# A change to a kernel

A Trainium2 kernel in Tile for eight cores. Each change is traced through the code before it is run; then its result is given, and at the end why.

## The inputs

From the reference program:

~~~python
kernel_name = 'mk_adj_ffn_d1_adj_r2_7227b1'
~~~

The reference program's inputs, by name, type and shape, before any split over the cores:

~~~text
x: bfloat16 [1354, 256]
adj: bfloat16 [1354, 1354]
L0_gnn_Wq: bfloat16 [256, 256]
L0_gnn_bq: bfloat16 [256]
L0_gnn_Wk: bfloat16 [256, 256]
L0_gnn_bk: bfloat16 [256]
L0_gnn_Wv: bfloat16 [256, 256]
L0_gnn_bv: bfloat16 [256]
L0_ffn_router_w: bfloat16 [256, 8]
L0_ffn_router_b: bfloat16 [8]
L0_ffn_w1: bfloat16 [8, 256, 512]
L0_ffn_b1: bfloat16 [8, 512]
L0_ffn_wg: bfloat16 [8, 512, 512]
L0_ffn_bg: bfloat16 [8, 512]
L0_ffn_wv: bfloat16 [8, 512, 512]
L0_ffn_bv: bfloat16 [8, 512]
L0_ffn_w2: bfloat16 [8, 512, 256]
L0_ffn_b2: bfloat16 [8, 256]
~~~

## The kernel

This version passes the check below. Lines that stand in the diff are not repeated here, as marked.

~~~python
# ... lines 1 to 10 stand in the diff
N = 1354
# ... lines 12 to 26 stand in the diff
        s["L0_ffn_" + k] = (ALL8, None, None)
    for k in ("b1", "bg", "bv"):
        s["L0_ffn_" + k] = (ALL8, None)
    return s
# ... lines 31 to 42 stand in the diff
    xk = sb.tile([128, 11, D], BF, name="xk")
    xo = sb.tile([QP, 2, D], BF, name="xo")
    wq = sb.tile([128, 2, D], BF, name="wq")
    wk = sb.tile([128, 2, D], BF, name="wk")
# ... lines 47 to 210 stand in the diff
            S[qi][c] = s
            nc.tensor.matmul(s[:, :cw], lhsT=id2b[:QP, :QP], rhs=adj[:, qi, c0:c0 + cw], start=True, stop=False)
            for k in range(2):
                nc.tensor.matmul(s[:, :cw], lhsT=tT[:, k, qi * QP:(qi + 1) * QP], rhs=xT[:, k, c0:c0 + cw], start=False, stop=(k == 1))
            nc.vector.reduce_max(out=mx[:, qi, c:c + 1], in_=s[:, :cw], axis=AX.X)
# ... lines 216 to 350 stand in the diff
~~~

## The check

Each version is built for the chip and then run in the instruction-level simulator with its race detector on. The run must end, and the outputs must be finite and agree with the reference within bounds. A version can fail by a data race, a semaphore race, a deadlock, NaN or inf, wrong values, a read of memory that it has not written, or a refusal by the build. The simulator fills memory that was never written with NaN and refuses most reads of bytes that still belong to an earlier tile. Tile gives a tile its slot at its first write; tiles of one tag take their slots in the order in which the code first writes them, while other ready work may be reordered; a deadlock over slots is found when the kernel is built. The race detector takes semaphore waits and drains, with what follows from them, as order. Queue order serves between TensorE's matmuls and transposes, except in the row-tile case below; on another engine it does not order a compute instruction's write after an earlier compute instruction's read, whatever the distance. It also counts as data races, when nothing orders them, two engines on one PSUM bank and 32-partition quadrant, reads included; two matmuls from different row tiles of one tiling mode into one bank and quadrant; and two Pool instructions in which different Q7 cores both read or both write the same 16 partitions, the cores being counted from each operand's start partition. A wait on an engine's compute instruction covers its earlier compute instructions. Most reads of SBUF or PSUM bytes last written under another tensor's name are refused, padding included.

## Change 1, to the kernel above

~~~diff
--- before.py
+++ after.py
@@ -1,10 +1,9 @@
 import concourse.bass as bass
-import concourse.tile as tile
 from concourse import mybir
-from concourse.masks import make_identity
 BF = mybir.dt.bfloat16
 F16 = mybir.dt.float16
 F32 = mybir.dt.float32
+U32 = mybir.dt.uint32
 ALU = mybir.AluOpType
 ACT = mybir.ActivationFunctionType
 AX = mybir.AxisListType
@@ -12,15 +11,14 @@
 D = 256
 H = 512
 E = 8
-STEP = 169
-QP = 86
-QO = (0, 85)
+QP = 85
 NQ = 2 * QP
 KT = [(i * 128, min(128, N - i * 128)) for i in range(11)]
 CH = [(0, 512), (512, 512), (1024, 330)]
 KG = ((0, 4), (4, 8), (8, 11))
 ALL8 = ("core_a", "core_b", "hbm")
 FP = 1024 + 16
+LAG = 4
 def input_shard_spec():
     s = {}
     for k in ("w1", "wg", "wv"):
@@ -31,12 +29,13 @@
 def kernel(tc, ins, outs):
     nc = tc.nc
     groups = [list(range(8))]
-    with tc.sbuf_pool(name="sb", bufs=1) as sb, tc.psum_pool(name="ps", bufs=6) as pp, tc.psum_pool(name="py", bufs=1) as py:
+    with tc.sbuf_pool(name="sb", bufs=1) as sb, tc.psum_pool(name="ps", bufs=8) as pp:
         fall = [sb.tile([128, 8, FP], BF, name=f"fall{h}") for h in range(2)]
         finr = sb.tile([QP, 8, 2 * D], BF, name="finr")
         with tc.collective(replica_groups=groups, shared_outs=[fall[0][:], fall[1][:], finr[:]], sems=3) as cc:
-            body(nc, tc, cc, sb, pp, py, fall, finr, ins, outs)
-def body(nc, tc, cc, sb, pp, py, fall, finr, ins, outs):
+            with tc.manual_schedule():
+                body(nc, tc, cc, sb, pp, fall, finr, ins, outs)
+def body(nc, tc, cc, sb, pp, fall, finr, ins, outs):
     def psum(shape, dt, name):
         return pp.tile(shape, dt, name=name, tag="ps")
     x = ins["x"]
@@ -47,164 +46,239 @@
     wv_a = sb.tile([128, 2, D], BF, name="wva")
     adj = sb.tile([QP, 2, N], BF, name="adj")
     w1 = sb.tile([128, 2, H], BF, name="w1")
-    wg = sb.tile([128, 4, H], BF, name="wg")
-    wv = sb.tile([128, 4, H], BF, name="wv")
+    wg = [sb.tile([128, 4, D], BF, name=f"wg{h}") for h in range(2)]
+    wv = [sb.tile([128, 4, D], BF, name=f"wv{h}") for h in range(2)]
     w2 = sb.tile([128, 2, E, 2, D], BF, name="w2")
     rw = sb.tile([128, 2, E], BF, name="rw")
     rb = sb.tile([1, E], BF, name="rb")
     b2 = sb.tile([E, D], BF, name="b2")
     bvr = sb.tile([1, D], BF, name="bvr")
     brow = sb.tile([14, 128], BF, name="brow")
-    start = nc.gpsimd.snap(nc.gpsimd.partition_id() * STEP)
-    for qi in range(2):
-        nc.gpsimd.dma_start(out=xo[:, qi, :], in_=x[bass.ds(start + QO[qi], QP), :])
+    id32 = sb.tile([128, 128], F32, name="id32")
+    id16 = sb.tile([128, 128], F16, name="id16")
+    idb = sb.tile([128, 128], BF, name="idb")
+    id2b = sb.tile([128, 128], BF, name="id2b")
+    ones_b = sb.tile([1, 128], BF, name="ones_b")
+    ones_f = sb.tile([1, 128], F32, name="ones_f")
+    eps = sb.tile([128, 1], F32, name="eps")
+    mvo = sb.tile([QP, 2, 2], F32, name="mvo")
+    rso = sb.tile([QP, 2], F32, name="rso")
+    xqh = sb.tile([QP, 2, D], F16, name="xqh")
+    xqT = sb.tile([128, 2, NQ], F16, name="xqT")
+    m16 = sb.tile([128, 2, D], F16, name="m16")
+    bT = sb.tile([128, 14], BF, name="bT")
+    bqk = sb.tile([128, 2], F32, name="bqk")
+    tT = sb.tile([128, 2, NQ], F16, name="tT")
+    mvk = sb.tile([128, 11, 2], F32, name="mvk")
+    rsk = sb.tile([128, 11], F32, name="rsk")
+    nbk = sb.tile([128, 11], F32, name="nbk")
+    xh = sb.tile([128, 11, D], F16, name="xh")
+    xT = sb.tile([128, 2, N], F16, name="xT")
+    w1T = sb.tile([128, 4, D], BF, name="w1T")
+    fsend = [sb.tile([128, FP], BF, name=f"fsend{h}") for h in range(2)]
+    wvT = sb.tile([128, 2, D], F16, name="wvT")
+    xbv = sb.tile([QP, 2, D], F32, name="xbv")
+    rwf = sb.tile([128, 2, E], F32, name="rwf")
+    rbf = sb.tile([1, E], F32, name="rbf")
+    mx = sb.tile([QP, 2, 3], F32, name="mx")
+    nmx = sb.tile([QP, 2], F32, name="nmx")
+    zc = sb.tile([QP, 2, 3], F32, name="zc")
+    rz = sb.tile([QP, 2], F32, name="rz")
+    P = [sb.tile([QP, N], F16, name=f"P{qi}") for qi in range(2)]
+    PT = [sb.tile([128, 11, QP], F16, name=f"PT{qi}") for qi in range(2)]
+    OT = [sb.tile([128, 2, QP], F16, name=f"OT{qi}") for qi in range(2)]
+    x1 = sb.tile([QP, 2, D], F32, name="x1")
+    x2 = sb.tile([QP, 2, D], F32, name="x2")
+    x2Tb = sb.tile([128, 2, NQ], BF, name="x2Tb")
+    x2Tf = sb.tile([128, 2, NQ], F32, name="x2Tf")
+    mv2 = sb.tile([QP, 2, 2], F32, name="mv2")
+    rs2 = sb.tile([QP, 2], F32, name="rs2")
+    g16 = sb.tile([QP, 2, E], F16, name="g16")
+    gT = sb.tile([E, NQ], F16, name="gT")
+    gbc = sb.tile([128, E, NQ], BF, name="gbc")
+    a0 = sb.tile([128, 32, NQ], BF, name="a0")
+    a1 = sb.tile([128, 32, NQ], BF, name="a1")
     for (i0, i1) in ((0, 4), (4, 8), (8, 10)):
         nc.sync.dma_start(out=xk[:, i0:i1, :], in_=x[i0 * 128:i1 * 128, :].rearrange("(n p) d -> p n d", p=128))
     nc.sync.dma_start(out=xk[:74, 10, :], in_=x[1280:N, :])
     nc.scalar.dma_start(out=wq[:], in_=ins["L0_gnn_Wq"].rearrange("(k p) d -> p k d", p=128))
     nc.scalar.dma_start(out=wk[:], in_=ins["L0_gnn_Wk"].rearrange("(k p) d -> p k d", p=128))
+    nc.scalar.preload_act_table_set("natural_log_exp_and_others")
+    pid = nc.gpsimd.partition_id()
+    start = nc.gpsimd.snap(nc.s_assert_within(pid * NQ - ((pid + 1) // 8) * (8 * NQ - N), 0, N - NQ))
+    nc.gpsimd.dma_start(out=xo[:], in_=x[bass.ds(start, NQ), :].rearrange("(q p) d -> p q d", q=2))
     nc.sync.dma_start(out=w1[:], in_=ins["L0_ffn_w1"][0].rearrange("(k p) f -> p k f", p=128))
-    nc.sync.dma_start(out=wg[:], in_=ins["L0_ffn_wg"][0].rearrange("(k p) f -> p k f", p=128))
-    nc.sync.dma_start(out=wv[:], in_=ins["L0_ffn_wv"][0].rearrange("(k p) f -> p k f", p=128))
-    nc.gpsimd.dma_start(out=brow[0:2, :], in_=ins["L0_gnn_bq"].rearrange("(k p) -> k p", p=128))
+    wsrc = {k: ins["L0_ffn_" + k][0].rearrange("(k p) (h f) -> h p k f", p=128, h=2) for k in ("wg", "wv")}
+    nc.sync.dma_start(out=brow[0:2, :], in_=ins["L0_gnn_bq"].rearrange("(k p) -> k p", p=128))
+    nc.sync.dma_start(out=wg[0][:], in_=wsrc["wg"][0])
+    nc.sync.dma_start(out=wv[0][:], in_=wsrc["wv"][0])
     for j, k in enumerate(("b1", "bg", "bv")):
-        nc.gpsimd.dma_start(out=brow[2 + 4 * j:6 + 4 * j, :], in_=ins["L0_ffn_" + k].rearrange("a (k p) -> (a k) p", p=128))
-    for qi in range(2):
-        nc.gpsimd.dma_start(out=adj[:, qi, :], in_=ins["adj"][bass.ds(start + QO[qi], QP), :])
+        nc.sync.dma_start(out=brow[2 + 4 * j:6 + 4 * j, :], in_=ins["L0_ffn_" + k].rearrange("a (k p) -> (a k) p", p=128))
+    nc.sync.dma_start(out=wg[1][:], in_=wsrc["wg"][1])
+    nc.sync.dma_start(out=wv[1][:], in_=wsrc["wv"][1])
+    nc.gpsimd.memset(id32[:], 0.0)
+    nc.gpsimd.affine_select(out=id32[:], in_=id32[:], compare_op=ALU.not_equal, fill=1.0, base=0, pattern=[[-1, 128]], channel_multiplier=1)
+    nc.gpsimd.tensor_copy(id16[:], id32[:])
+    nc.gpsimd.dma_start(out=adj[:], in_=ins["adj"][bass.ds(start, NQ), :].rearrange("(q p) d -> p q d", q=2))
+    nc.vector.memset(ones_b[:], 1.0)
+    nc.vector.memset(ones_f[:], 1.0)
+    nc.vector.memset(eps[:], 1e-5)
+    nc.vector.memset(mvk[:, 10, :], 1.0)
     nc.sync.dma_start(out=wv_a[:], in_=ins["L0_gnn_Wv"].rearrange("(k p) d -> p k d", p=128))
     nc.sync.dma_start(out=bvr[:], in_=ins["L0_gnn_bv"][:].unsqueeze(0))
     nc.sync.dma_start(out=rw[:], in_=ins["L0_ffn_router_w"].rearrange("(k p) e -> p k e", p=128))
     nc.sync.dma_start(out=rb[:], in_=ins["L0_ffn_router_b"][:].unsqueeze(0))
     nc.sync.dma_start(out=b2[:], in_=ins["L0_ffn_b2"][:, :])
     w2v = ins["L0_ffn_w2"].rearrange("e (h k p) d -> h p e k d", p=128, k=2)
-    for h in range(2):
-        for ft in range(2):
-            nc.sync.dma_start(out=w2[:, h, :, ft, :], in_=w2v[h][:, :, ft, :])
-    id32 = sb.tile([128, 128], F32, name="id32")
-    make_identity(nc, id32[:])
-    id16 = sb.tile([128, 128], F16, name="id16")
-    idb = sb.tile([128, 128], BF, name="idb")
-    id2b = sb.tile([128, 128], BF, name="id2b")
-    nc.gpsimd.tensor_copy(id16[:], id32[:])
-    nc.gpsimd.tensor_copy(idb[:], id32[:])
-    nc.gpsimd.tensor_scalar(out=id2b[:], in0=id32[:], scalar1=2.0, scalar2=0.0, op0=ALU.mult, op1=ALU.add)
-    ones_b = sb.tile([1, 128], BF, name="ones_b")
-    nc.vector.memset(ones_b[:], 1.0)
-    ones_f = sb.tile([1, 128], F32, name="ones_f")
-    nc.vector.memset(ones_f[:], 1.0)
-    eps = sb.tile([128, 1], F32, name="eps")
-    nc.vector.memset(eps[:], 1e-5)
-    nc.scalar.preload_act_table_set("natural_log_exp_and_others")
+    for ft in range(2):
+        nc.sync.dma_start(out=w2[:, 0, :, ft, :], in_=w2v[0][:, :, ft, :])
     def rstd(out, var):
         p = out.shape[0]
         nc.scalar.activation(out, var, ACT.Ln, bias=eps[:p, :])
         nc.scalar.activation(out, out, ACT.Exp, scale=-0.5)
-    mvo = sb.tile([QP, 2, 2], F32, name="mvo")
-    rso = sb.tile([QP, 2], F32, name="rso")
-    xqh = sb.tile([QP, 2, D], F16, name="xqh")
-    xqT = sb.tile([128, 2, NQ], F16, name="xqT")
-    ps_q = psum([128, 2, NQ], F16, "ps_q")
-    for qi in range(2):
-        st = sb.tile([128, 6], F32, name="st_o", tag="st", bufs=6)
-        nc.vector.bn_stats(out=st[:QP, :], in_=xo[:, qi, :])
-        nc.vector.bn_aggr(out=mvo[:, qi, :], in_=st[:QP, :])
-    rstd(rso[:], mvo[:, :, 1])
-    for qi in range(2):
-        nc.vector.tensor_scalar(out=xqh[:, qi, :], in0=xo[:, qi, :], scalar1=mvo[:, qi, 0:1], scalar2=rso[:, qi:qi + 1], op0=ALU.subtract, op1=ALU.mult)
+    def bn(out, src):
+        p = src.shape[0]
+        st = sb.tile([128, 6], F32, name="st", tag="st", bufs=8)
+        nc.vector.bn_stats(out=st[:p, :], in_=src)
+        nc.vector.bn_aggr(out=out, in_=st[:p, :])
+    def key_stats(i):
+        p = KT[i][1]
+        bn(mvk[:p, i, :], xk[:p, i, :])
+    def key_stats_act(i):
+        p = KT[i][1]
+        scr = sb.tile([128, D], BF, name="scr", tag="scr", bufs=2)
+        nc.scalar.activation(scr[:p, :], xk[:p, i, :], ACT.Copy, scale=1.0 / D, accum_out=mvk[:p, i, 0:1])
+        nc.scalar.activation(scr[:p, :], xk[:p, i, :], ACT.Square, scale=1.0 / 16.0, accum_out=mvk[:p, i, 1:2])
+    def key_fix(i):
+        p = KT[i][1]
+        nc.vector.scalar_tensor_tensor(out=nbk[:p, i:i + 1], in0=mvk[:p, i, 0:1], scalar=-1.0, in1=mvk[:p, i, 0:1], op0=ALU.mult, op1=ALU.mult)
+        nc.vector.tensor_tensor(out=mvk[:p, i, 1:2], in0=mvk[:p, i, 1:2], in1=nbk[:p, i:i + 1], op=ALU.add)
+    def key_nb(g):
+        i0, i1 = KG[g]
+        nc.vector.scalar_tensor_tensor(out=nbk[:, i0:i1], in0=mvk[:, i0:i1, 0], scalar=-1.0, in1=rsk[:, i0:i1], op0=ALU.mult, op1=ALU.mult)
+    def key_norm(i, eng):
+        p = KT[i][1]
+        eng.tensor_scalar(out=xh[:p, i, :], in0=xk[:p, i, :], scalar1=rsk[:p, i:i + 1], scalar2=nbk[:p, i:i + 1], op0=ALU.mult, op1=ALU.add)
+    def key_rstd(g):
+        i0, i1 = KG[g]
+        rstd(rsk[:, i0:i1], mvk[:, i0:i1, 1])
+    ps_x = [None] * 3
+    def key_tr(i):
+        g = i // 4
+        k0, p = KT[i]
+        if ps_x[g] is None:
+            ps_x[g] = psum([128, 2, 512], F16, f"ps_x{g}")
         for k in range(2):
-            nc.tensor.transpose(ps_q[:, k, qi * QP:(qi + 1) * QP], xqh[:, qi, k * 128:(k + 1) * 128], id16[:QP, :QP])
+            nc.tensor.transpose(ps_x[g][:, k, k0 - g * 512:k0 - g * 512 + p], xh[:p, i, k * 128:(k + 1) * 128], id16[:p, :p])
+    def key_evac(g):
+        c0, cw = CH[g]
+        nc.scalar.copy(xT[:, :, c0:c0 + cw], ps_x[g][:, :, :cw])
     ps_m = psum([128, 2, D], F32, "ps_m")
     for dh in range(2):
         for ok in range(2):
             nc.tensor.matmul(ps_m[:, dh, :], lhsT=wq[:, ok, dh * 128:(dh + 1) * 128], rhs=wk[:, ok, :], start=(ok == 0), stop=(ok == 1))
-    m16 = sb.tile([128, 2, D], F16, name="m16")
+    for i in (0, 1, 2):
+        key_stats(i)
+    key_stats_act(3)
+    key_fix(3)
+    key_rstd(0)
+    for i in (4, 5):
+        key_stats(i)
+    key_nb(0)
+    key_norm(0, nc.vector)
+    key_norm(1, nc.gpsimd)
+    key_stats(6)
+    key_stats_act(7)
+    key_norm(2, nc.vector)
+    key_norm(3, nc.gpsimd)
+    nc.gpsimd.tensor_copy(idb[:], id32[:])
     nc.scalar.activation(m16[:], ps_m[:], ACT.Copy, scale=1.0 / 16.0)
+    for qi in range(2):
+        bn(mvo[:, qi, :], xo[:, qi, :])
+    key_fix(7)
+    rstd(rso[:], mvo[:, :, 1])
+    key_rstd(1)
+    for i in (8, 9):
+        key_stats(i)
+    for i in range(4):
+        key_tr(i)
+    for qi in range(2):
+        nc.vector.tensor_scalar(out=xqh[:, qi, :], in0=xo[:, qi, :], scalar1=mvo[:, qi, 0:1], scalar2=rso[:, qi:qi + 1], op0=ALU.subtract, op1=ALU.mult)
+    key_nb(1)
+    key_norm(4, nc.vector)
+    key_norm(5, nc.gpsimd)
+    key_stats(10)
+    key_norm(6, nc.vector)
+    key_norm(7, nc.gpsimd)
+    key_evac(0)
+    key_rstd(2)
+    ps_q = psum([128, 2, 2, QP + 1], F16, "ps_q")
+    for qi in range(2):
+        for k in range(2):
+            nc.tensor.transpose(ps_q[:, k, qi, :QP], xqh[:, qi, k * 128:(k + 1) * 128], id16[:QP, :QP])
+    nc.vector.tensor_copy(xqT[:].rearrange("p k (q t) -> p k q t", q=2), ps_q[:, :, :, :QP])
     ps_b = psum([128, 14], BF, "ps_b")
     nc.tensor.transpose(ps_b[:], brow[:], idb[:14, :14])
-    bT = sb.tile([128, 14], BF, name="bT")
     nc.scalar.copy(bT[:], ps_b[:])
+    ps_t = psum([128, 2, NQ], F32, "ps_t")
+    for dh in range(2):
+        for dk in range(2):
+            nc.tensor.matmul(ps_t[:, dh, :], lhsT=m16[:, dk, dh * 128:(dh + 1) * 128], rhs=xqT[:, dk, :], start=(dk == 0), stop=(dk == 1))
     ps_bq = psum([128, 2], F32, "ps_bq")
     for dh in range(2):
         for ok in range(2):
             nc.tensor.matmul(ps_bq[:, dh:dh + 1], lhsT=wk[:, ok, dh * 128:(dh + 1) * 128], rhs=bT[:, ok:ok + 1], start=(ok == 0), stop=(ok == 1))
-    bqk = sb.tile([128, 2], F32, name="bqk")
     nc.scalar.activation(bqk[:], ps_bq[:], ACT.Copy, scale=1.0 / 16.0)
-    nc.vector.tensor_copy(xqT[:], ps_q[:])
-    ps_t = psum([128, 2, NQ], F32, "ps_t")
-    for dh in range(2):
-        for dk in range(2):
-            nc.tensor.matmul(ps_t[:, dh, :], lhsT=m16[:, dk, dh * 128:(dh + 1) * 128], rhs=xqT[:, dk, :], start=(dk == 0), stop=(dk == 1))
-    tT = sb.tile([128, 2, NQ], F16, name="tT")
     for dh in range(2):
         nc.scalar.activation(tT[:, dh, :], ps_t[:, dh, :], ACT.Identity, bias=bqk[:, dh:dh + 1])
-    mvk = sb.tile([128, 11, 2], F32, name="mvk")
-    rsk = sb.tile([128, 11], F32, name="rsk")
-    nbk = sb.tile([128, 11], F32, name="nbk")
-    nc.vector.memset(mvk[:, 10, :], 1.0)
-    xh = sb.tile([128, 11, D], F16, name="xh")
-    xT = sb.tile([128, 2, N], F16, name="xT")
-    scr = sb.tile([128, D], BF, name="scr", tag="scr", bufs=2)
-    for gi, (i0, i1) in enumerate(KG):
-        for i in range(i0, i1):
-            k0, p = KT[i]
-            if i % 4 == 3:
-                nc.scalar.activation(scr[:p, :], xk[:p, i, :], ACT.Copy, scale=1.0 / D, accum_out=mvk[:p, i, 0:1])
-                nc.scalar.activation(scr[:p, :], xk[:p, i, :], ACT.Square, scale=1.0 / 16.0, accum_out=mvk[:p, i, 1:2])
-                nc.vector.scalar_tensor_tensor(out=nbk[:p, i:i + 1], in0=mvk[:p, i, 0:1], scalar=-1.0, in1=mvk[:p, i, 0:1], op0=ALU.mult, op1=ALU.mult)
-                nc.vector.tensor_tensor(out=mvk[:p, i, 1:2], in0=mvk[:p, i, 1:2], in1=nbk[:p, i:i + 1], op=ALU.add)
-            else:
-                st = sb.tile([128, 6], F32, name="st_k", tag="st", bufs=6)
-                nc.vector.bn_stats(out=st[:p, :], in_=xk[:p, i, :])
-                nc.vector.bn_aggr(out=mvk[:p, i, :], in_=st[:p, :])
-        rstd(rsk[:, i0:i1], mvk[:, i0:i1, 1])
-        nc.vector.scalar_tensor_tensor(out=nbk[:, i0:i1], in0=mvk[:, i0:i1, 0], scalar=-1.0, in1=rsk[:, i0:i1], op0=ALU.mult, op1=ALU.mult)
-        ps_x = psum([128, 2, 512], F16, "ps_x")
-        for i in range(i0, i1):
-            k0, p = KT[i]
-            if i % 2 == 0:
-                nc.vector.tensor_scalar(out=xh[:p, i, :], in0=xk[:p, i, :], scalar1=rsk[:p, i:i + 1], scalar2=nbk[:p, i:i + 1], op0=ALU.mult, op1=ALU.add)
-            else:
-                nc.gpsimd.tensor_scalar(out=xh[:p, i, :], in0=xk[:p, i, :], scalar1=rsk[:p, i:i + 1], scalar2=nbk[:p, i:i + 1], op0=ALU.mult, op1=ALU.add)
-            for k in range(2):
-                nc.tensor.transpose(ps_x[:, k, k0 - i0 * 128:k0 - i0 * 128 + p], xh[:p, i, k * 128:(k + 1) * 128], id16[:p, :p])
-        c0, cw = CH[gi]
-        nc.scalar.copy(xT[:, :, c0:c0 + cw], ps_x[:, :, :cw])
-    fsend = [sb.tile([128, FP], BF, name=f"fsend{h}") for h in range(2)]
     ps_w1 = psum([128, 4, D], BF, "ps_w1")
     for dk in range(2):
         for hk in range(4):
             nc.tensor.transpose(ps_w1[:, hk, dk * 128:(dk + 1) * 128], w1[:, dk, hk * 128:(hk + 1) * 128], idb[:])
-    w1T = sb.tile([128, 4, D], BF, name="w1T")
-    nc.scalar.copy(w1T[:], ps_w1[:])
-    ps_bf = psum([128, 8], F32, "ps_bf")
-    for h in range(2):
+    nc.vector.tensor_copy(w1T[:, 0:2, :], ps_w1[:, 0:2, :])
+    nc.scalar.copy(w1T[:, 2:4, :], ps_w1[:, 2:4, :])
+    for i in range(4, 8):
+        key_tr(i)
+    key_nb(2)
+    key_norm(8, nc.vector)
+    key_norm(9, nc.gpsimd)
+    key_norm(10, nc.vector)
+    key_evac(1)
+    nc.gpsimd.tensor_scalar(out=id2b[:], in0=id32[:], scalar1=2.0, scalar2=0.0, op0=ALU.mult, op1=ALU.add)
+    ps_bf = psum([128, 2, 4], F32, "ps_bf")
+    def fuse_bias(h):
         for j, w in enumerate((wg, wv)):
             for f2 in range(2):
-                ft = 2 * h + f2
-                col = 4 * h + 2 * j + f2
+                col = 2 * j + f2
                 for hk in range(4):
-                    nc.tensor.matmul(ps_bf[:, col:col + 1], lhsT=w[:, hk, ft * 128:(ft + 1) * 128], rhs=bT[:, 2 + hk:3 + hk], start=(hk == 0), stop=(hk == 3))
-    for h in range(2):
+                    nc.tensor.matmul(ps_bf[:, h, col:col + 1], lhsT=w[h][:, hk, f2 * 128:(f2 + 1) * 128], rhs=bT[:, 2 + hk:3 + hk], start=(hk == 0), stop=(hk == 3))
         bo = fsend[h][:, 1024:].bitcast(F32)
         for j in range(2):
-            nc.vector.tensor_tensor(out=bo[:, 2 * j:2 * j + 2], in0=ps_bf[:, 4 * h + 2 * j:4 * h + 2 * j + 2], in1=bT[:, 6 + 4 * j + 2 * h:8 + 4 * j + 2 * h], op=ALU.add)
-        nc.vector.memset(bo[:, 4:8], 0.0)
-    def fuse(h):
-        for dk in range(2):
-            ps_f = psum([128, 2, D], F32, "ps_f")
-            for j, w in enumerate((wg, wv)):
-                for hk in range(4):
-                    nc.tensor.matmul(ps_f[:, j, :], lhsT=w1T[:, hk, dk * 128:(dk + 1) * 128], rhs=w[:, hk, h * D:(h + 1) * D], start=(hk == 0), stop=(hk == 3))
-            nc.scalar.copy(fsend[h][:, dk * 512:(dk + 1) * 512], ps_f[:].rearrange("p j f -> p (j f)"))
-        inc = cc.remote_dma_broadcast_einops(fall[h][:].bitcast(mybir.dt.uint32), fsend[h][:].bitcast(mybir.dt.uint32), remote_sem=cc.sems[h], repeat="R p f -> S p R f")
+            nc.vector.tensor_tensor(out=bo[:, 2 * j:2 * j + 2], in0=ps_bf[:, h, 2 * j:2 * j + 2], in1=bT[:, 6 + 4 * j + 2 * h:8 + 4 * j + 2 * h], op=ALU.add)
+    def fuse(h, dk, eng):
+        ps_f = psum([128, 2, D], F32, "ps_f")
+        for j, w in enumerate((wg, wv)):
+            for hk in range(4):
+                nc.tensor.matmul(ps_f[:, j, :], lhsT=w1T[:, hk, dk * 128:(dk + 1) * 128], rhs=w[h][:, hk, :], start=(hk == 0), stop=(hk == 3))
+        dst = fsend[h][:, dk * 512:(dk + 1) * 512]
+        srcp = ps_f[:].rearrange("p j f -> p (j f)")
+        if eng is nc.scalar:
+            nc.scalar.copy(dst, srcp)
+        else:
+            eng.tensor_copy(dst, srcp)
+    def send(h):
+        inc = cc.remote_dma_broadcast_einops(fall[h][:].bitcast(U32), fsend[h][:].bitcast(U32), remote_sem=cc.sems[h], repeat="R p f -> S p R f")
         cc.wait_inc(cc.sems[h], inc, acquire=[fall[h][:]])
-    fuse(0)
+    for h in range(2):
+        nc.gpsimd.memset(fsend[h][:, 1024 + 8:], 0.0)
+    fuse(0, 0, nc.scalar)
+    for i in range(8, 11):
+        key_tr(i)
+    key_evac(2)
+    fuse(0, 1, nc.vector)
+    fuse_bias(0)
+    send(0)
     S = [[None] * 3, [None] * 3]
-    mx = sb.tile([QP, 2, 3], F32, name="mx")
-    nmx = sb.tile([QP, 2], F32, name="nmx")
-    zc = sb.tile([QP, 2, 3], F32, name="zc")
-    rz = sb.tile([QP, 2], F32, name="rz")
-    P = [sb.tile([QP, N], F16, name=f"P{qi}") for qi in range(2)]
     def scores(qi):
         for c, (c0, cw) in enumerate(CH):
             s = psum([QP, 512], F32, f"S{qi}{c}")
@@ -216,135 +290,170 @@
         nc.vector.tensor_reduce(out=nmx[:, qi:qi + 1], in_=mx[:, qi, :], axis=AX.X, op=ALU.max, negate=True)
         for c, (c0, cw) in enumerate(CH):
             nc.scalar.activation(P[qi][:, c0:c0 + cw], S[qi][c][:, :cw], ACT.Exp, bias=nmx[:, qi:qi + 1], accum_out=zc[:, qi, c:c + 1])
+    def p_tr(qi, g, eng):
+        i0, i1 = KG[g]
+        ps_p = psum([128, 4, QP + 1], F16, f"ps_p{qi}")
+        for i in range(i0, i1):
+            k0, kp = KT[i]
+            nc.tensor.transpose(ps_p[:kp, i - i0, :QP], P[qi][:, k0:k0 + kp], id16[:QP, :QP])
+        if g < 2:
+            eng.tensor_copy(PT[qi][:, i0:i1, :], ps_p[:, :i1 - i0, :QP])
+        else:
+            eng.tensor_copy(PT[qi][:, 8:10, :], ps_p[:, 0:2, :QP])
+            eng.tensor_copy(PT[qi][:74, 10, :], ps_p[:74, 2, :QP])
+    def pv(qi):
+        ps_o = psum([128, 2, QP], F32, f"ps_o{qi}")
+        for dh in range(2):
+            for i in range(11):
+                k0, kp = KT[i]
+                nc.tensor.matmul(ps_o[:, dh, :], lhsT=xh[:kp, i, dh * 128:(dh + 1) * 128], rhs=PT[qi][:kp, i, :], start=(i == 0), stop=(i == 10))
+        nc.vector.tensor_copy(OT[qi][:], ps_o[:])
+    def zsum(qi):
         nc.vector.reduce_sum(out=rz[:, qi:qi + 1], in_=zc[:, qi, :], axis=AX.X)
         nc.vector.reciprocal(rz[:, qi:qi + 1], rz[:, qi:qi + 1])
+    def project(qi):
+        ps_a = psum([QP, D], F32, f"ps_a{qi}")
+        for dh in range(2):
+            nc.tensor.matmul(ps_a[:], lhsT=OT[qi][:, dh, :], rhs=wvT[:, dh, :], start=(dh == 0), stop=(dh == 1))
+        nc.vector.scalar_tensor_tensor(out=x1[:, qi, :], in0=ps_a[:], scalar=rz[:, qi:qi + 1], in1=xbv[:, qi, :], op0=ALU.mult, op1=ALU.add)
+        bn(mv2[:, qi, :], x1[:, qi, :])
+        rstd(rs2[:, qi:qi + 1], mv2[:, qi, 1:2])
+    def norm2(qi):
+        nc.vector.tensor_scalar(out=x2[:, qi, :], in0=x1[:, qi, :], scalar1=mv2[:, qi, 0:1], scalar2=rs2[:, qi:qi + 1], op0=ALU.subtract, op1=ALU.mult)
+    def turn2(qi):
+        q0 = qi * QP
+        ps_2 = psum([128, 2, QP], F32, f"ps_2{qi}")
+        for k in range(2):
+            nc.tensor.transpose(ps_2[:, k, :], x2[:, qi, k * 128:(k + 1) * 128], id32[:QP, :QP])
+        nc.scalar.copy(x2Tf[:, :, q0:q0 + QP], ps_2[:])
+        nc.vector.tensor_copy(x2Tb[:, :, q0:q0 + QP], ps_2[:])
+    yacc = [None, None]
+    def residual(qi):
+        for dt in range(2):
+            nc.tensor.matmul(yacc[dt][:, qi * QP:(qi + 1) * QP], lhsT=x1[:, qi, dt * 128:(dt + 1) * 128], rhs=id32[:QP, :QP], start=(qi == 0), stop=False)
+    m8 = [sb.tile([QP, 8], F32, name=f"m8{qi}") for qi in range(2)]
+    ng = [sb.tile([QP, 1], F32, name=f"ng{qi}") for qi in range(2)]
+    zz = [sb.tile([QP, 1], F32, name=f"zz{qi}") for qi in range(2)]
+    ee = [sb.tile([QP, E], F32, name=f"ee{qi}") for qi in range(2)]
+    gg = [sb.tile([QP, E], F32, name=f"gg{qi}") for qi in range(2)]
+    ps_r = [None, None]
+    def route_a(qi):
+        q0 = qi * QP
+        ps_r[qi] = psum([QP, E], F32, f"ps_r{qi}")
+        nc.tensor.matmul(ps_r[qi][:], lhsT=ones_f[:, :QP], rhs=rbf[:], start=True, stop=False)
+        for k in range(2):
+            nc.tensor.matmul(ps_r[qi][:], lhsT=x2Tf[:, k, q0:q0 + QP], rhs=rwf[:, k, :], start=False, stop=(k == 1))
+        nc.vector.max(out=m8[qi][:], in_=ps_r[qi][:])
+        nc.vector.tensor_scalar(out=ng[qi][:], in0=m8[qi][:, 0:1], scalar1=-1.0, scalar2=None, op0=ALU.mult)
+        nc.scalar.activation(ee[qi][:], ps_r[qi][:], ACT.Exp, bias=ng[qi][:], accum_out=zz[qi][:])
+    def route_b(qi):
+        nc.vector.reciprocal(zz[qi][:], zz[qi][:])
+        nc.vector.scalar_tensor_tensor(out=gg[qi][:], in0=ps_r[qi][:], scalar=m8[qi][:, 1:2], in1=ee[qi][:], op0=ALU.is_ge, op1=ALU.mult)
+        nc.vector.tensor_scalar(out=g16[:, qi, :], in0=gg[qi][:], scalar1=zz[qi][:], scalar2=None, op0=ALU.mult)
     scores(0)
+    nc.gpsimd.tensor_copy(rwf[:], rw[:])
+    nc.gpsimd.tensor_copy(rbf[:], rb[:])
     scores(1)
+    ps_bv = psum([128, D], F32, "ps_bv")
+    nc.tensor.matmul(ps_bv[:QP, :], lhsT=ones_b[:, :QP], rhs=bvr[:], start=True, stop=True)
+    p_tr(0, 0, nc.vector)
+    p_tr(0, 1, nc.vector)
+    p_tr(0, 2, nc.vector)
+    fuse(1, 0, nc.scalar)
+    pv(0)
+    zsum(0)
     ps_wv = psum([128, 2, D], BF, "ps_wv")
     for ok in range(2):
         for dh in range(2):
             nc.tensor.transpose(ps_wv[:, dh, ok * 128:(ok + 1) * 128], wv_a[:, ok, dh * 128:(dh + 1) * 128], idb[:])
-    wvT = sb.tile([128, 2, D], F16, name="wvT")
     nc.scalar.copy(wvT[:], ps_wv[:])
-    ps_bv = psum([128, D], F32, "ps_bv")
-    nc.tensor.matmul(ps_bv[:QP, :], lhsT=ones_b[:, :QP], rhs=bvr[:], start=True, stop=True)
-    xbv = sb.tile([QP, 2, D], F32, name="xbv")
     for qi in range(2):
         nc.vector.tensor_tensor(out=xbv[:, qi, :], in0=ps_bv[:QP, :], in1=xo[:, qi, :], op=ALU.add)
-    rwf = sb.tile([128, 2, E], F32, name="rwf")
-    nc.gpsimd.tensor_copy(rwf[:], rw[:])
-    rbf = sb.tile([1, E], F32, name="rbf")
-    nc.gpsimd.tensor_copy(rbf[:], rb[:])
-    x1 = sb.tile([QP, 2, D], F32, name="x1")
-    x2 = sb.tile([QP, 2, D], F32, name="x2")
-    x2Tb = sb.tile([128, 2, NQ], BF, name="x2Tb")
-    x2Tf = sb.tile([128, 2, NQ], F32, name="x2Tf")
-    mv2 = sb.tile([QP, 2, 2], F32, name="mv2")
-    rs2 = sb.tile([QP, 2], F32, name="rs2")
-    g16 = sb.tile([QP, 2, E], F16, name="g16")
-    gT = sb.tile([E, NQ], F16, name="gT")
-    gbc = sb.tile([128, E, NQ], BF, name="gbc")
-    def attend(qi):
-        q0 = qi * QP
-        PT = sb.tile([128, 11, QP], F16, name=f"PT{qi}")
-        for (i0, i1) in KG:
-            ps_p = psum([128, 4, QP], F16, f"ps_p{qi}")
-            for i in range(i0, i1):
-                k0, kp = KT[i]
-                nc.tensor.transpose(ps_p[:kp, i - i0, :], P[qi][:, k0:k0 + kp], id16[:QP, :QP])
-            if i1 < 11:
-                nc.vector.tensor_copy(PT[:, i0:i1, :], ps_p[:, :i1 - i0, :])
-            else:
-                nc.vector.tensor_copy(PT[:, 8:10, :], ps_p[:, 0:2, :])
-                nc.vector.tensor_copy(PT[:74, 10, :], ps_p[:74, 2, :])
-        ps_o = psum([128, 2, QP], F32, f"ps_o{qi}")
-        for dh in range(2):
-            for i in range(11):
-                k0, kp = KT[i]
-                nc.tensor.matmul(ps_o[:, dh, :], lhsT=xh[:kp, i, dh * 128:(dh + 1) * 128], rhs=PT[:kp, i, :], start=(i == 0), stop=(i == 10))
-        OT = sb.tile([128, 2, QP], F16, name=f"OT{qi}")
-        nc.vector.tensor_copy(OT[:], ps_o[:])
-        ps_a = psum([QP, D], F32, f"ps_a{qi}")
-        for dh in range(2):
-            nc.tensor.matmul(ps_a[:], lhsT=OT[:, dh, :], rhs=wvT[:, dh, :], start=(dh == 0), stop=(dh == 1))
-        nc.vector.scalar_tensor_tensor(out=x1[:, qi, :], in0=ps_a[:], scalar=rz[:, qi:qi + 1], in1=xbv[:, qi, :], op0=ALU.mult, op1=ALU.add)
-        st = sb.tile([128, 6], F32, name="st2", tag="st", bufs=6)
-        nc.vector.bn_stats(out=st[:QP, :], in_=x1[:, qi, :])
-        nc.vector.bn_aggr(out=mv2[:, qi, :], in_=st[:QP, :])
-        rstd(rs2[:, qi:qi + 1], mv2[:, qi, 1:2])
-        nc.vector.tensor_scalar(out=x2[:, qi, :], in0=x1[:, qi, :], scalar1=mv2[:, qi, 0:1], scalar2=rs2[:, qi:qi + 1], op0=ALU.subtract, op1=ALU.mult)
-        ps_2 = psum([128, 2, QP], F32, f"ps_2{qi}")
-        for k in range(2):
-            nc.tensor.transpose(ps_2[:, k, :], x2[:, qi, k * 128:(k + 1) * 128], id32[:QP, :QP])
-        nc.vector.tensor_copy(x2Tb[:, :, q0:q0 + QP], ps_2[:])
-        nc.scalar.copy(x2Tf[:, :, q0:q0 + QP], ps_2[:])
-    def route(qi):
-        q0 = qi * QP
-        ps_r = psum([QP, E], F32, f"ps_r{qi}")
-        nc.tensor.matmul(ps_r[:], lhsT=ones_f[:, :QP], rhs=rbf[:], start=True, stop=False)
-        for k in range(2):
-            nc.tensor.matmul(ps_r[:], lhsT=x2Tf[:, k, q0:q0 + QP], rhs=rwf[:, k, :], start=False, stop=(k == 1))
-        m8 = sb.tile([QP, 8], F32, name=f"m8{qi}")
-        ng = sb.tile([QP, 1], F32, name=f"ng{qi}")
-        zz = sb.tile([QP, 1], F32, name=f"zz{qi}")
-        ee = sb.tile([QP, E], F32, name=f"ee{qi}")
-        gg = sb.tile([QP, E], F32, name=f"gg{qi}")
-        nc.vector.max(out=m8[:], in_=ps_r[:])
-        nc.vector.tensor_scalar(out=ng[:], in0=m8[:, 0:1], scalar1=-1.0, scalar2=None, op0=ALU.mult)
-        nc.scalar.activation(ee[:], ps_r[:], ACT.Exp, bias=ng[:], accum_out=zz[:])
-        nc.vector.reciprocal(zz[:], zz[:])
-        nc.vector.scalar_tensor_tensor(out=gg[:], in0=ps_r[:], scalar=m8[:, 1:2], in1=ee[:], op0=ALU.is_ge, op1=ALU.mult)
-        nc.vector.tensor_scalar(out=g16[:, qi, :], in0=gg[:], scalar1=zz[:], scalar2=None, op0=ALU.mult)
-    attend(0)
-    fuse(1)
-    attend(1)
-    route(0)
-    route(1)
-    for e2 in range(4):
+    p_tr(1, 0, nc.vector)
+    p_tr(1, 1, nc.vector)
+    p_tr(1, 2, nc.vector)
+    project(0)
+    fuse(1, 1, nc.scalar)
+    fuse_bias(1)
+    norm2(0)
+    pv(1)
+    zsum(1)
+    send(1)
+    for ft in range(2):
+        nc.gpsimd.dma_start(out=w2[:, 1, :, ft, :], in_=w2v[1][:, :, ft, :])
+    yacc[0] = psum([128, NQ], F32, "yacc0")
+    yacc[1] = psum([128, NQ], F32, "yacc1")
+    turn2(0)
+    project(1)
+    residual(0)
+    route_a(0)
+    norm2(1)
+    route_b(0)
+    residual(1)
+    turn2(1)
+    route_a(1)
+    route_b(1)
+    nc.scalar.preload_act_table(ACT.Silu)
+    def gates(e2, eng):
         ps_gb = psum([128, 2, NQ], F32, "ps_gb")
         for j in range(2):
             for qi in range(2):
                 nc.tensor.matmul(ps_gb[:, j, qi * QP:(qi + 1) * QP], lhsT=g16[:, qi, 2 * e2 + j:2 * e2 + j + 1].to_broadcast([QP, 128]), rhs=id16[:QP, :QP], start=True, stop=True)
-        nc.scalar.copy(gbc[:, 2 * e2:2 * e2 + 2, :], ps_gb[:])
-    ps_g = psum([E, NQ], F16, "ps_g")
-    for qi in range(2):
-        nc.tensor.transpose(ps_g[:, qi * QP:(qi + 1) * QP], g16[:, qi, :], id16[:QP, :QP])
-    nc.scalar.copy(gT[:], ps_g[:])
-    yacc = [py.tile([128, NQ], F32, name=f"yacc{dt}") for dt in range(2)]
-    a0 = sb.tile([128, 32, NQ], BF, name="a0")
-    a1 = sb.tile([128, 32, NQ], BF, name="a1")
-    for h in range(2):
-        for e in range(8):
-            bias = fall[h][:, e, 1024:].bitcast(F32)
-            for f2 in range(2):
-                s = 16 * h + 2 * e + f2
-                gv = psum([128, 2, NQ], F32, "gv")
-                for j in range(2):
-                    for k in range(2):
-                        c0 = k * 512 + j * 256 + f2 * 128
-                        nc.tensor.matmul(gv[:, j, :], lhsT=fall[h][:, e, c0:c0 + 128], rhs=x2Tb[:, k, :], start=(k == 0), stop=(k == 1))
-                sg = sb.tile([128, NQ], BF, name="sg", tag="sg", bufs=4)
-                nc.scalar.activation(sg[:], gv[:, 0, :], ACT.Silu, bias=bias[:, f2:f2 + 1])
-                nc.vector.scalar_tensor_tensor(out=a0[:, s, :], in0=gv[:, 1, :], scalar=bias[:, 2 + f2:3 + f2], in1=sg[:], op0=ALU.add, op1=ALU.mult)
-                eng = nc.gpsimd if f2 else nc.vector
-                eng.tensor_tensor(out=a1[:, s, :], in0=a0[:, s, :], in1=gbc[:, e, :], op=ALU.mult)
-                for dt in range(2):
-                    nc.tensor.matmul(yacc[dt][:], lhsT=w2[:, h, e, f2, dt * 128:(dt + 1) * 128], rhs=a1[:, s, :], start=(s == 0), stop=False)
-    for dt in range(2):
-        nc.tensor.matmul(yacc[dt][:], lhsT=b2[:, dt * 128:(dt + 1) * 128], rhs=gT[:], start=False, stop=True)
-    yT = sb.tile([128, 2, NQ], F32, name="yT")
+        if eng is nc.scalar:
+            nc.scalar.copy(gbc[:, 2 * e2:2 * e2 + 2, :], ps_gb[:])
+        else:
+            eng.tensor_copy(gbc[:, 2 * e2:2 * e2 + 2, :], ps_gb[:])
+    def gated_bias():
+        ps_g = psum([E, 2, QP + 1], F16, "ps_g")
+        for qi in range(2):
+            nc.tensor.transpose(ps_g[:, qi, :QP], g16[:, qi, :], id16[:QP, :QP])
+        nc.vector.tensor_copy(gT[:].rearrange("p (q t) -> p q t", q=2), ps_g[:, :, :QP])
+        for dt in range(2):
+            nc.tensor.matmul(yacc[dt][:], lhsT=b2[:, dt * 128:(dt + 1) * 128], rhs=gT[:], start=False, stop=False)
+    GATES = {1: (0, nc.vector), 2: (1, nc.scalar), 5: (2, nc.vector), 8: (3, nc.scalar)}
+    def second(s):
+        h, e, f2 = s // 16, (s % 16) // 2, s % 2
+        for dt in range(2):
+            nc.tensor.matmul(yacc[dt][:], lhsT=w2[:, h, e, f2, dt * 128:(dt + 1) * 128], rhs=a1[:, s, :], start=False, stop=(s == 31))
+    for s in range(32):
+        h, e, f2 = s // 16, (s % 16) // 2, s % 2
+        bias = fall[h][:, e, 1024:].bitcast(F32)
+        gv = psum([128, 2, NQ], F32, "gv")
+        for j in range(2):
+            for k in range(2):
+                c0 = k * 512 + j * 256 + f2 * 128
+                nc.tensor.matmul(gv[:, j, :], lhsT=fall[h][:, e, c0:c0 + 128], rhs=x2Tb[:, k, :], start=(k == 0), stop=(k == 1))
+        if s in GATES:
+            gates(*GATES[s])
+        if s == 3:
+            gated_bias()
+        sg = sb.tile([128, NQ], BF, name="sg", tag="sg", bufs=4)
+        nc.scalar.activation(sg[:], gv[:, 0, :], ACT.Silu, bias=bias[:, f2:f2 + 1])
+        nc.vector.scalar_tensor_tensor(out=a0[:, s, :], in0=gv[:, 1, :], scalar=bias[:, 2 + f2:3 + f2], in1=sg[:], op0=ALU.add, op1=ALU.mult)
+        eng = nc.vector if s % 3 == 0 or s >= 30 else nc.gpsimd
+        eng.tensor_tensor(out=a1[:, s, :], in0=a0[:, s, :], in1=gbc[:, e, :], op=ALU.mult)
+        if s >= LAG:
+            second(s - LAG)
+    for s in range(32 - LAG, 32):
+        second(s)
+    yT = sb.tile([128, 2, NQ], BF, name="yT")
     nc.vector.tensor_copy(yT[:, 0, :], yacc[0][:])
     nc.scalar.copy(yT[:, 1, :], yacc[1][:])
     fin = sb.tile([QP, 2, D], BF, name="fin")
     for qi in range(2):
-        ps_y = psum([QP, 2, 128], F32, f"ps_y{qi}")
+        ps_y = psum([QP, D], BF, f"ps_y{qi}")
         for dt in range(2):
-            nc.tensor.transpose(ps_y[:, dt, :], yT[:, dt, qi * QP:(qi + 1) * QP], id32[:])
-        nc.vector.tensor_tensor(out=fin[:, qi, :], in0=ps_y[:].rearrange("p a b -> p (a b)"), in1=x1[:, qi, :], op=ALU.add)
+            nc.tensor.transpose(ps_y[:, dt * 128:(dt + 1) * 128], yT[:, dt, qi * QP:(qi + 1) * QP], idb[:])
+        if qi == 0:
+            nc.vector.tensor_copy(fin[:, qi, :], ps_y[:])
+        else:
+            nc.scalar.copy(fin[:, qi, :], ps_y[:])
     inc = cc.remote_dma_broadcast_einops(finr[:], fin[:].rearrange("p a b -> p (a b)"), remote_sem=cc.sems[2], repeat="R p f -> S p R f")
     cc.wait_inc(cc.sems[2], inc, acquire=[finr[:]])
+    lap = 8 * NQ - N
     fv = finr[:].rearrange("p r (q d) -> p r q d", q=2)
-    ov = outs[0][0:STEP * 8, :].rearrange("(r t) d -> t r d", r=8)
-    nc.sync.dma_start(out=ov[0:QP], in_=fv[:, :, 0, :])
-    nc.scalar.dma_start(out=ov[QP:STEP], in_=fv[1:1 + STEP - QP, :, 1, :])
-    nc.sync.dma_start(out=outs[0][STEP * 8:N, :], in_=fv[QP - 2:QP, 7, 1, :])
+    ov = outs[0][0:NQ * 7, :].rearrange("(r q p) d -> q p r d", r=7, q=2)
+    nc.sync.dma_start(out=ov[0], in_=fv[:, 0:7, 0, :])
+    nc.scalar.dma_start(out=ov[1], in_=fv[:, 0:7, 1, :])
+    nc.sync.dma_start(out=outs[0][NQ * 7:N - QP, :], in_=fv[lap:, 7, 0, :])
+    nc.scalar.dma_start(out=outs[0][N - QP:N, :], in_=fv[:, 7, 1, :])
~~~

### Trace

1. Hunks in diff order.
 - Header: `make_identity` and `tile` imports go, `U32` comes, `QP = 85`, `QO` and `STEP` go, `LAG = 4`.
 - Pools: one PSUM pool, tag "ps", eight bufs; `body` runs under `tc.manual_schedule()`.
 - SBUF tiles hoisted; `wg` and `wv` split by half.
 - Loads: `start` recomputed, `xo` and `adj` loaded in one DMA each, biases moved to sync, second half of `w2` to gpsimd; identity built inline.
 - Keys: statistics, normalising, transposes and evacuation interleaved by hand.
 - Fusing and sending: `ps_bf` held across both halves, padding memset on gpsimd.
 - Attention and routing: split into `p_tr`, `pv`, `zsum`, `project`, `norm2`, `turn2`, `residual`, `route_a`, `route_b`.
 - Expert loop: `gates` driven by the table `GATES`, `gated_bias` at trip 3, second matmul lagging by 4.
 - Output: residual comes through `yacc`, `yT` is bf16, new output slices.

2. Row ranges. `start` is `pid * NQ - ((pid + 1) // 8) * (8 * NQ - N)` with NQ = 170 and 8·170 − 1354 = 6. Core 0 gets 0, core 3 gets 510, core 7 gets 1190 − 6 = 1184, and 1184 + 170 = 1354. The assertion's bound `N - NQ` is 1184, so the DMA stays inside x. The outputs: cores 0 to 6 cover 0..1189. `outs[0][NQ * 7:N - QP, :]` is 1190..1268, 79 rows, from `fv[6:, 7, 0, :]`, rows 6..84, which begin at 1184 + 6 = 1190. The last 85 rows are 1269..1353, from q = 1 of core 7, beginning at 1184 + 85. All agree.

3. Does the odd width 85 harm 2-byte transposes? The Trainium skill's PSUM page says such transposes write pairs as one word, with an odd count zeroing the half-word that follows. `ps_q`, `ps_p` and `ps_g` have runs of `QP + 1` = 86 elements, 172 bytes, a multiple of 4; the zero falls in column 85 of each run, which `:QP` never reads. The suspicion closes. `ps_y` uses 128-wide runs and `ps_2` is fp32.

4. Keys. Are the statistics of each group complete before its `key_rstd`? Group 0 has tiles 0, 1, 2 by `bn` and 3 by `key_stats_act` plus `key_fix(3)`, all before `key_rstd(0)`. Group 1 has 4, 5, 6 and `key_fix(7)` before `key_rstd(1)`. Group 2 has 8, 9 and then `key_stats(10)` before `key_rstd(2)`; rows 74..127 of tile 10 come from `nc.vector.memset(mvk[:, 10, :], 1.0)`. `key_tr(0..3)` follow norms 0..3, `key_tr(4..7)` follow norms 4..7, and `key_tr(8..10)` follow the last norms. Every read finds a writer.

5. PSUM slots. First writes run `ps_m`, `ps_x0`, `ps_q`, `ps_b`, `ps_t`, `ps_bq`, `ps_w1`, `ps_x1`, then `ps_f`, `ps_x2`, `ps_f`, `ps_bf`. Does the long life of `ps_bf`, until `fuse_bias(1)`, starve the scores? Six S tiles, `ps_bf` and `ps_bv` make eight. `p_tr(0, 0, …)` then needs a slot, and S00..S02 were released by the Exp instructions of `scores(0)`, already issued. Later `yacc` holds two and `gv` shares the remaining six; each `gv` is read by its own trip. With slots drawn from a free pool no cycle arises.

6. Accumulation in `yacc`. `residual(0)` has `start=(qi == 0)` true on columns 0..84, which clears the bits of the bank on all four quadrants; `residual(1)` has start False on 85..169, where bits are clear, so it overwrites. `gated_bias` and `second` then add, and s = 31 stops. The written-bit rule of that page makes these sums right.

7. `fsend` padding. `memset(fsend[h][:, 1024 + 8:], 0.0)` covers bf16 columns 1032..1039, and `bo[:, 0:4]` covers 1024..1031. With `dk` 0 and 1 covering 0..1023, the full 1040 columns are written before `send(h)`.

8. Expert loop, by hand. `GATES = {1: (0, nc.vector), 2: (1, nc.scalar), 5: (2, nc.vector), 8: (3, nc.scalar)}`; `gates(e2, …)` writes `gbc[:, 2 * e2:2 * e2 + 2, :]`, and is the only writer of `gbc`. Trip s reads `gbc[:, e, :]` with e = (s % 16) // 2.
 - s = 12: e = 6, written at s = 8. s = 8: e = 4, written at s = 5. s = 4: e = 2, written at s = 2. These close.
 - s = 0: e = 0. `if s in GATES` is false for 0. The trip goes on to `eng.tensor_tensor(out=a1[:, s, :], in0=a0[:, s, :], in1=gbc[:, e, :], op=ALU.mult)` with `eng` vector, because 0 % 3 == 0.
 - s = 1: `gates(0, nc.vector)` now writes `gbc[:, 0:2, :]`, after the read.

9. Does any line write `gbc` before trip 0? The hoisted line is only `sb.tile([128, E, NQ], BF, name="gbc")`, which writes nothing; the removed `for e2 in range(4)` block had filled all eight experts before the loop. Could the write be moved ahead? A later write in program order is ordered after an earlier read, and vector executes both in code order: the read at trip 0 and the copy at trip 1. So the read at s = 0 meets bytes that no instruction has written, and in fact a tile without any first write yet.

10. Remaining places. `gated_bias` at s = 3 reads `g16` and `b2`, both written. `second(s - LAG)` at s = 4 reads `a1[:, 0, :]`, written in trip 0 from the bad operand. `yT` and `idb` agree in bf16 for the last transposes.

11. Weighing. The only fault found is the first trip's read of `gbc`, certain on every schedule and on every core. If memory were read anyway it would give NaN, but the refusal of an unwritten read is met first. The forecast is a read of never-written memory.

Verdict before the run: it reads memory that it has not written, or goes out of bounds (chance of passing: 4 in 100).

### Result

The version read memory that it had not written, or went out of bounds.

~~~text
concourse.bass_interp.WorkerFailure: Worker process crashed during simulation: 1 (exit code 1), 2 (exit code 1), 3 (exit code 1), 4 (exit code 1), 5 (exit code 1), 6 (exit code 1), 7 (exit code 1), 8 (exit code 1)
Worker 1 raised RuntimeError: Attempt to read data for sbuf tensor gbc_170 (id: 71) accessed memory that's uninitialized
(The other workers' errors are in this exception's `raised`, and on stderr.)
~~~

## Trying a fix

Steps 8 and 9 found this fault. The refused `gbc_170` is the `gbc` tile, read at s = 0 for expert 0, while `GATES` runs `gates(0, nc.vector)` only at s = 1. The repair must write expert 0 before trip 0's multiply; key 0 does so.

~~~diff
--- before.py
+++ after.py
@@ -411,5 +411,5 @@
         for dt in range(2):
             nc.tensor.matmul(yacc[dt][:], lhsT=b2[:, dt * 128:(dt + 1) * 128], rhs=gT[:], start=False, stop=False)
-    GATES = {1: (0, nc.vector), 2: (1, nc.scalar), 5: (2, nc.vector), 8: (3, nc.scalar)}
+    GATES = {0: (0, nc.vector), 2: (1, nc.scalar), 5: (2, nc.vector), 8: (3, nc.scalar)}
     def second(s):
         h, e, f2 = s // 16, (s % 16) // 2, s % 2
~~~

With key 0, `gates(0, nc.vector)` writes `gbc[:, 0:2, :]` after the first `gv` matmuls and before the multiply of trip 0. Experts 2, 4 and 6 are first read at trips 4, 8 and 12, after trips 2, 5 and 8. `g16` is complete by then, and `ps_gb` adds no slot, only comes one trip earlier. What remains is a second fault in the later loop or the output, which the early stop would have hidden. Chance of passing: 88 in 100.

The patched version passed the check.

The pass confirms that `gbc` is written before its reads and that the rest of the version, output included, satisfies the check; the patched version was not run on a chip. The patch cures the fault. It gives up only the delay of the first `gates` call to trip 1; the later calls and the lag of four stay. No other place calls for mending. The change's other hunks passed together, so none is proven alone.

## Why change 1 failed

The check's own rule decides: most reads of bytes that were never written are refused, and the read of `gbc` by trip 0's `tensor_tensor` is one of them. Before the change, the removed `for e2 in range(4)` block filled `gbc` for all eight experts ahead of the loop, so no trip depended on when a slice was written.

A chip would be harmed too: by the code, `a1[:, 0, :]` would be formed from whatever the bytes of `gbc` held, and `second(0)` would add it into `yacc`. That is not run.

The trace in hindsight. The forecast before the first run was right, and by the real cause: steps 8 and 9 decided it.
Step 5 says "Six S tiles, `ps_bf` and `ps_bv` make eight" and that the release was by Exp "already issued". Both hold in the printed code: the first write of each of these eight tiles comes before `p_tr(0, 0, nc.vector)`, and so do the Exp instructions of `scores(0)`, the last readers of S00..S02.
The pass of the patched version, which differs only in one key of `GATES`, agrees with step 5 that no cycle over slots arises.

To carry over. When a block that filled a whole table before a loop is scattered into the loop by trip number, list for each slice its writing trip and its first reading trip, beginning with trip 0.
